# A change to a kernel

A Trainium2 kernel in raw Bass. Each change is traced through the code before it is run; then its result is given, and at the end why.

## The inputs

From the reference program:

~~~python
kernel_name = 'mk_flamingo_gated_d2_seqx_r4_c5b442'
~~~

The reference program's inputs, by name, type and shape:

~~~text
x: float32 [32, 256, 256]
ctx_1024: float32 [32, 77, 256]
g_xattn: float32 [2]
g_ffn: float32 [2]
L0_xattn_wq: float32 [256, 256]
L0_xattn_bq: float32 [256]
L0_xattn_wk: float32 [256, 256]
L0_xattn_bk: float32 [256]
L0_xattn_wv: float32 [256, 256]
L0_xattn_bv: float32 [256]
L0_xattn_wo: float32 [256, 256]
L0_xattn_bo: float32 [256]
L0_ffn_gate_weight: float32 [16, 256]
L0_ffn_We_gate: float32 [16, 256, 128]
L0_ffn_We_up: float32 [16, 256, 128]
L0_ffn_We_down: float32 [16, 128, 256]
L0_ffn_Ws_gate: float32 [256, 256]
L0_ffn_Ws_up: float32 [256, 256]
L0_ffn_Ws_down: float32 [256, 256]
L1_xattn_Wq: float32 [256, 256]
L1_xattn_Wk: float32 [256, 256]
L1_xattn_Wv: float32 [256, 256]
L1_xattn_Wo: float32 [256, 256]
L1_ffn_w1: float32 [1024, 256]
L1_ffn_conv_w: float32 [1024, 1, 3]
L1_ffn_conv_b: float32 [1024]
L1_ffn_w2: float32 [256, 1024]
~~~

## The kernel

This version passes the check below. Parts that the changes do not touch are left out, as marked.

~~~python
from contextlib import ExitStack
import numpy as np
import concourse.bass as bass
from concourse import mybir
F32 = mybir.dt.float32
F16 = mybir.dt.float16
F32R = mybir.dt.float32r
I32 = mybir.dt.int32
U32 = mybir.dt.uint32
ALU = mybir.AluOpType
ACT = mybir.ActivationFunctionType
AX = mybir.AxisListType
P = 128
BATCH, SEQ, D, CTX = 32, 256, 256, 77
# ... lines 15 to 23 left out
TPB = SEQ // P
TILES = BATCH * TPB
E, TOPK, INTER = 16, 2, 128
INTER_S = 256
HID = 1024
HC = HID // P
PAIRS = TILES * P * TOPK
MT_TILES = ((PAIRS - E) // P + E + 1) // 2 * 2
EPS = 1e-5
MAGIC = 12582912.0
OFF16 = 1536.0
# ... lines 35 to 66 left out
def repeat(ap, dims):
    return bass.AP(ap.tensor, ap.offset, [list(ap.ap[0])] + [list(d) for d in dims])
def build(nc, a, out):
    ctx = ExitStack()
    with ctx:
        def sb(name, shape, dt=F32):
            return ctx.enter_context(nc.sbuf_tensor(name, shape, dt))
# ... lines 74 to 79 left out
        def const(name):
            c, n = CONST[name]
            return cst[:, c:c + n]
        ident = const("ident")
        ones = const("ones")
        ident16 = sb("ident16", [P, P], F16)
# ... lines 86 to 89 left out
        tg = sb("tg", [P, 4])
        carrier = sb("carrier", [P, 1])
        carrier2 = sb("carrier2", [P, 1])
        half_neg = sb("half_neg", [P, TPB])
        w_att = sb("w_att", [P, 4, 2, D])
        w_gate = sb("w_gate", [P, 2, E])
        stat_m = sb("stat_m", [P, TILES, 1])
        stat_r = sb("stat_r", [P, TILES, 1])
        top = sb("top", [P, TILES, TOPK])
        pos = sb("pos", [P, TOPK, TILES])
# ... lines 100 to 112 stand in the diff
            name = name if isinstance(name, str) else name[0]
            if name not in s:
                s[name] = sem(name)
            return s[name]
        def wait(eng, name, value):
            if isinstance(value, int) and value <= 0:
                return
            if not isinstance(name, str) and name[1] == 1:
                value = value + PER_LAYER[name[0]]
            eng.wait_ge(S(name), value)
# ... lines 123 to 125 left out
        PER_LAYER.update((n, BATCH) for n in ("var", "rstd", "xn", "xnT_mm", "xnT", "k_mm", "kTh", "kTl", "kBh", "kBl", "v_mm", "vB",
                                              "q_mm", "qh", "ql", "mxT_mm", "mxT", "oT_mm", "oT", "proj", "x_out"))
# ... lines 128 to 134 left out
        def wait_alone(eng, name, value):
            wait(eng, name, value)
            if eng is nc.gpsimd:
                eng.tensor_tensor(carrier2[:], half_neg[:, 0:1], half_neg[:, 0:1], ALU.add)
            else:
                eng.memset(carrier[:], 0.0)
        def slots(eng, n, body, unroll=2, tail=1):
            turns = n // unroll
            for i in range(unroll):
                body(i, i)
            with eng.Fori(1, turns - tail) as j:
                for u in range(unroll):
                    body(unroll * j + u, u)
            for i in range(n - tail * unroll, n):
                body(i, i % unroll)
        def staged(eng, n, unroll, stages):
            def body(j, u):
                for lead, f in stages:
                    if not isinstance(j, int) or 0 <= j + lead < n:
                        f(j + lead, (u + lead) % unroll)
            for j in range(-max(lead for lead, _ in stages), 0):
                body(j, j % unroll)
            slots(eng, n, body, unroll=unroll, tail=2)
        def nth(i, par, per, unroll=2):
            return (i - par + unroll) * (per // unroll)
        def last(i, n):
            return isinstance(i, int) and i == n - 1
        def early(i, n):
            return isinstance(i, int) and i < n
# ... lines 164 to 166 left out
        def _(sp):
            sp.dma_start(cst[:], a["consts"]).then_inc(S("const_in"), 16)
            sp.dma_start(head_rows_in[:], a["head_rows"]).then_inc(S("head_rows_in"), 16)
            sp.dma_start(bias[:], a["bias_T"]).then_inc(S("small_in"), 16)
            sp.dma_start(bo_row[:], bass.AP(a["bo"].tensor, 0, [[0, P], [1, D]])).then_inc(S("small_in"), 16)
# ... lines 172 to 177 stand in the diff
            act.wait_ge(S("small_in"), SMALL)
            act.activation(tg[:], gates[:], ACT.Tanh).then_inc(S("tanh"), 1)
        @part("vector")
        def _(dve):
            dve.wait_ge(S("const_in"), 16)
            dve.tensor_copy(ident16[:], ident).then_inc(S("ident16"), 1)
            dve.wait_ge(S("head_rows_in"), 16)
            dve.tensor_copy(minus_head[:], head_rows_in[:]).then_inc(S("ident16"), 1)
            dve.wait_ge(S("tanh"), 1)
            dve.tensor_scalar(bo_row[:], bo_row[:], tg[:, 0:1], None, ALU.mult).then_inc(S("bo_gated"), 1)
        @part("gpsimd")
        def _(pool):
            pool.memset(half_neg[:], -0.5).then_inc(S("half_neg"), 1)
            pool.memset(zeros[:], 0.0).then_inc(S("zeros"), 1)
# ... lines 192 to 195 left out
        def attention(L):
# ... lines 197 to 246 left out
            def _(sp):
                if L == 1:
                    wait(sp, ("proj", 0), BATCH)
                    for r in range(RING):
                        sp.wait_ge(S(f"y_out{r}"), 16 * MT_TILES // RING)
# ... lines 252 to 254 left out
                if L == 0:
                    sp.wait_ge(S("ident16"), 2)
                def load(i, par):
# ... lines 258 to 262 left out
                    if L == 0:
                        if not early(i, 2):
                            wait(sp, q("bn"), 2 * (i - 1))
                        sp.dma_start(x[:, bass.ds(TPB * i, TPB), :],
                                     a["x"].rearrange("(t p) d -> p t d", p=P)[:, bass.ds(TPB * i, TPB), :]
                                     ).then_inc(S(f"x_in{par}"), 16)
                    if L == 0:
                        if early(i, 1):
                            sp.wait_ge(S("zeros"), 1)
                            for u, n in enumerate(("Ws_gate", "Ws_up")):
                                sp.dma_start(w_sgu[:, :, u], a[n].rearrange("(k p) n -> p k n", p=P)
# ... lines 274 to 282 stand in the diff
                def maxima_T(i, par):
                    wait(pe, q("mx"), 8 * i + 8)
                    wait(pe, q("kTl"), i + 1)
                    if router and not early(i, 2):
                        wait(pe, "el", i - 1)
                    for t in range(TPB):
                        mm = pe.transpose(kb[:, 256 + t * P:256 + (t + 1) * P], mx[:, t, :], ident)
# ... lines 290 to 301 left out
                def project(i, par):
                    wait(pe, q("oT"), i + 1)
                    wait(pe, q("ql"), i + 2 if not last(i, BATCH) else i + 1)
# ... lines 305 to 309 left out
                def scores_T(i, par):
# ... lines 311 to 313 left out
                    for g in range(CH):
                        if g >= 2:
                            wait(pe, q("exp"), 5 * i + g - 1)
                        for u in range(2):
# ... lines 318 to 320 left out
                            high, low = (kb_[par][:, hf, c * P:(c + 1) * P] for kb_ in (kBh, kBl))
# ... lines 322 to 326 left out
                def project_kqv(i, par):
# ... lines 328 to 338 left out
                    if not early(i, 2):
                        wait(pe, q("x_out"), i - 1)
# ... lines 341 to 382 left out
                def router_T(i, par):
                    wait(pe, "xn2", i + 1)
                    wait(pe, q("xnT"), min(i + 3, BATCH) if isinstance(i, int) else i + 3)
# ... lines 386 to 390 left out
                def router_logits(i, par):
                    wait(pe, "x2T", i + 1)
                    wait(pe, q("kTl"), min(i + 3, BATCH) if isinstance(i, int) else i + 3)
# ... lines 394 to 416 left out
                if L == 1:
                    pe.wait_ge(S("ye"), MT_TILES)
# ... lines 419 to 427 left out
                def body(i, par):
                    maxima_T(i, par)
                    if not last(i, BATCH):
                        tokens_T(i + 1, 1 - par)
                    if not early(i, 1):
                        project(i - 1, 1 - par)
                    scores_T(i, par)
                    if not last(i, BATCH):
                        project_kqv(i + 1, 1 - par)
                    interleaved(i, par)
                    if router and not early(i, 1):
                        router_T(i - 1, 1 - par)
                        router_logits(i - 1, 1 - par)
                    output_T(i, par)
# ... lines 442 to 447 left out
            def _(act):
# ... lines 449 to 502 left out
                def router_exp(i):
# ... lines 504 to 506 left out
                    act.activation(el[:].rearrange("p a b -> p (a b)"), kb[:, 256:256 + TPB * E], ACT.Exp,
                                   scale=-1.0).then_inc(S("el"), 1)
                tokens_T(0)
                keys_queries(0, 0)
                def body(i, par):
                    maxima_T(i)
                    if not last(i, BATCH):
                        tokens_T(i + 1)
                    exps(i)
                    if not last(i, BATCH):
                        keys_queries(i + 1, 1 - par)
                    if router and not early(i, 1):
                        router_copy(i - 1)
                        router_exp(i - 1)
                    output_T(i)
# ... lines 522 to 526 left out
            def _(dve):
# ... lines 528 to 533 left out
                def stat(i, par):
# ... lines 535 to 560 left out
                def keys_queries(i, par):
                    wait(dve, q("kTh"), i + 1)
                    for hf in range(HALF):
                        o, h, r = kTl[:, hf, :], kTh[:, hf, :].bitcast(F32), kb[:, hf * CTX:(hf + 1) * CTX]
                        if L == 0:
                            ins = dve.scalar_tensor_tensor(o, r, bias[:, 1, hf:hf + 1], h, ALU.add, ALU.subtract)
                        else:
                            ins = dve.tensor_tensor(o, r, h, ALU.subtract)
                    ins.then_inc(S(q("kTl")), 1)
                    wait(dve, q("qh"), i + 1)
                    for hf in range(HALF):
                        o, h, r = ql[par][:, hf, :], qh[par][:, hf, :].bitcast(F32), pj[:, hf * SEQ:(hf + 1) * SEQ]
                        if L == 0:
                            ins = dve.scalar_tensor_tensor(o, r, bias[:, 0, hf:hf + 1], h, ALU.add, ALU.subtract)
                        else:
                            ins = dve.tensor_tensor(o, r, h, ALU.subtract)
# ... lines 577 to 582 left out
                def largest(i, n):
                    t, g = divmod(n, 4)
                    wait(dve, q("s_mm"), 8 * i + n + 1)
                    if n == 0 and not early(i, 1):
                        wait(dve, q("mxT_mm"), i)
                    dve.tensor_reduce(mx[:, t, 4 * g:4 * g + 4],
                                      sc[n % 2][:, 0:4 * CTX].rearrange("p (h k) -> p h k", h=4),
                                      AX.X, ALU.max).then_inc(S(q("mx")), 1)
# ... lines 591 to 599 left out
                def residual(i):
                    wait(dve, q("proj"), i + 1)
                    if L == 0:
                        wait(dve, "x_bias", i + 1)
                    for t in range(TPB):
                        ins = dve.scalar_tensor_tensor(tile(i, t), pj[:, t * D:(t + 1) * D], tg[:, L:L + 1], tile(i, t),
                                                       ALU.mult, ALU.add)
                    ins.then_inc(S(q("x_out")), 1)
# ... lines 608 to 624 left out
                    dve.tensor_copy(stat_m[:, bass.ds(TPB * i, TPB), :], mv2[:, :, 0:1]).then_inc(S("stat"), 1)
# ... lines 626 to 656 left out
                def body(i, par):
# ... lines 658 to 661 left out
                    ahead = not (isinstance(i, int) and i >= BATCH - 2)
# ... lines 663 to 686 left out
            def _(pool):
# ... lines 688 to 694 left out
                def rsqrt(i):
                    wait(pool, q("var"), i + 1)
                    pool.tensor_tensor(rstd[:], var[:], half_neg[:], ALU.pow).then_inc(S(q("rstd")), 1)
                def spread(i, par):
                    for src, dst, name in ((kTh, kBh, "kBh"), (kTl, kBl, "kBl")):
# ... lines 700 to 702 left out
                        for hf in range(HALF):
                            ins = pool.tensor_tensor(dst[par][:, hf, 0:ROWS].rearrange("p (h k) -> p h k", h=HH),
# ... lines 705 to 707 left out
                def add_bias(i):
                    wait(pool, q("xn"), i + 1)
                    xt = x[:, bass.ds(TPB * i, TPB), :]
# ... lines 711 to 715 left out
                def gather(i, par):
# ... lines 717 to 721 left out
                    for t in range(TPB):
                        for k in range(TOPK):
                            n = TOPK * t + k
                            pool.indirect_dma_start(
                                yg[par][:, n, :], None, slot_y[:],
                                bass.IndirectOffsetOnAxis(ap=idx[par][:, n:n + 1], axis=0)).then_inc(S(f"yg{par}"), 16)
# ... lines 728 to 739 left out
                def body(i, par):
                    if router and not early(i, 1):
                        wait(pool, "var2", i)
                        pool.tensor_tensor(rstd2[:], var2[:], half_neg[:], ALU.pow).then_inc(S("rstd2"), 1)
                    ahead = not (isinstance(i, int) and i >= BATCH - 2)
                    if ahead:
                        rsqrt(i + 2)
                        if L == 0:
                            add_bias(i + 2)
                    if not last(i, BATCH):
                        spread(i + 1, 1 - par)
                    if combine and ahead and not (isinstance(i, int) and i + 3 >= BATCH):
                        gather(i + 3, 1 - par)
# ... lines 753 to 761 left out
        both = rb("both", [P, TILES, E])
# ... lines 763 to 774 left out
        def _(pe):
            pe.wait_ge(S("both"), 1)
            for b in range(2):
                r = both[:].rearrange("p t e -> p (t e)")[:, 512 * b:512 * (b + 1)]
                pe.matmul(banks[b][:], ones, r, start=True, stop=True).then_inc(S("counts"), 1)
                pe.matmul(banks[2 + b][:], const("before"), r, start=True, stop=True).then_inc(S("counts"), 1)
        @part("vector")
        def _(dve):
            step = [0]
            def done(ins):
                step[0] += 1
                ins.then_inc(S("route"), 1)
                dve.wait_ge(S("route"), step[0])
            dve.wait_ge(S("hot"), TOPK * BATCH)
            dve.tensor_tensor(both[:], hot[:, 0], hot[:, 1], ALU.add).then_inc(S("both"), 1)
# ... lines 790 to 817 left out
            for b in range(2):
                o = other[:].rearrange("p t e -> p (t e)")[:, 512 * b:512 * (b + 1)]
                ins = dve.tensor_tensor(o, o, banks[2 + b][:], ALU.add)
# ... lines 821 to 845 left out
        def bk(par, n):
            return banks[4 * par + n]
        @part("gpsimd")
        def _(pool):
            pool.wait_ge(S("routed"), 1)
            pool.wait_ge(S("zero_out"), 16 * BATCH)
            def scatter(i, par):
                if not early(i, 2):
                    wait(pool, f"sent{par}", nth(i, par, 64) - 64)
                pool.tensor_copy(sidx[par][:].rearrange("p (t k) -> p k t", k=TOPK),
                                 slot[:, :, bass.ds(TPB * i, TPB)]).then_inc(S("sidx"), 1)
                wait(pool, "xb", i + 1)
                wait_alone(pool, "sidx", i + 1)
                for t in range(TPB):
                    for k in range(TOPK):
                        n = TOPK * t + k
                        pool.indirect_dma_start(slot_x[:], bass.IndirectOffsetOnAxis(ap=sidx[par][:, n:n + 1], axis=0),
                                                xb[par][:, t, :], None).then_inc(S(f"sent{par}"), 16)
# ... lines 864 to 869 stand in the diff
                    wait(dve, "xsT_mm", i - 1)
                for t in range(TPB):
                    xt = x[:, bass.ds(TPB * i + t, 1), :].rearrange("p a b -> p (a b)")
                    ins = dve.tensor_scalar(xb[par][:, t, :], xt, stat_m[:, bass.ds(TPB * i + t, 1), 0],
                                            stat_r[:, bass.ds(TPB * i + t, 1), 0], ALU.subtract, ALU.mult)
                ins.then_inc(S("xb"), 1)
            def gated(i, par):
# ... lines 877 to 880 left out
                dve.tensor_tensor(hs[par][:].rearrange("p k n -> p (k n)"), sg[par][:].rearrange("p k n -> p (k n)"),
                                  bk(par, 2)[:], ALU.mult).then_inc(S("hs"), 1)
            def residual(i, par):
                wait(dve, "sd_mm", i + 1)
                for t in range(TPB):
                    xt = x[:, bass.ds(TPB * i + t, 1), :].rearrange("p a b -> p (a b)")
                    ins = dve.scalar_tensor_tensor(xt, bk(par, 3)[:, t * D:(t + 1) * D], tg[:, 2:3], xt,
                                                   ALU.mult, ALU.add)
                ins.then_inc(S("xs_out"), 1)
# ... lines 890 to 896 stand in the diff
                residual(i, par)
                if not last(i, BATCH):
                    gated(i + 1, 1 - par)
            slots(dve, BATCH, body)
        @part("scalar")
        def _(act):
            act.wait_ge(S("routed"), 1)
            def half(i, par):
# ... lines 905 to 907 left out
                act.activation(xsT[par][:].rearrange("p k n -> p (k n)"), bk(par, 0)[:], ACT.Copy).then_inc(S("xsT"), 1)
# ... lines 909 to 911 left out
                act.activation(sg[par][:].rearrange("p k n -> p (k n)"), bk(par, 1)[:], ACT.Silu).then_inc(S("sg"), 1)
            slots(act, BATCH, half)
        @part("tensor")
        def _(pe):
# ... lines 916 to 936 left out
            def down(i, par):
# ... lines 938 to 940 left out
                for t in range(TPB):
                    for k in range(2):
                        mm = pe.matmul(bk(par, 3)[:, t * D:(t + 1) * D], hs[par][:, k, t * P:(t + 1) * P],
                                       w_sdn[:, k, :], start=k == 0, stop=k == 1)
# ... lines 945 to 950 stand in the diff
                    gate_up(i + 1, 1 - par)
                down(i, par)
            slots(pe, BATCH, body)
        @part("sync")
        def _(sp):
# ... lines 956 to 963 left out
            def load(j, r):
                if not early(j, RING):
                    wait(sp, "xeT_mm", j - RING + 1)
                sp.dma_start(xe[r][:], slot_x[bass.ds(j * P, P), :]).then_inc(S(f"xe{r}"), 16)
            def store(j, r):
                wait(sp, "ye", j + 1)
                sp.dma_start(slot_y[bass.ds(j * P, P), :], ye[r][:]).then_inc(S(f"y_out{r}"), 16)
            staged(sp, MT_TILES, RING, [(7, load), (0, store)])
        @part("tensor")
        def _(pe):
# ... lines 974 to 992 left out
            def turn_h(j, r):
# ... lines 994 to 996 left out
                pe.transpose(bk(r % 2, 3)[:, 0:P], he[r % 2][:], ident).then_inc(S("heT_mm"), 1)
# ... lines 998 to 1006 left out
        def _(act):
            def copy_x(j, r):
# ... lines 1009 to 1011 left out
                act.activation(xeT[r % 2][:].rearrange("p k n -> p (k n)"), bk(r % 2, 0)[:, 0:2 * P],
                               ACT.Copy).then_inc(S("xeT"), 1)
            def silu(j, r):
                wait(act, "gu_mm", j + 1)
                if not early(j, 2):
                    wait(act, "he", j - 1)
                act.activation(ge[r % 2][:], bk(r % 2, 1)[:, 0:INTER], ACT.Silu).then_inc(S("ge"), 1)
            staged(act, MT_TILES, RING, [(2, silu), (3, copy_x)])
        @part("vector")
        def _(dve):
            def gated(j, r):
# ... lines 1023 to 1025 left out
                dve.tensor_tensor(he[r % 2][:], ge[r % 2][:], bk(r % 2, 1)[:, INTER:2 * INTER],
                                  ALU.mult).then_inc(S("he"), 1)
            def copy_h(j, r):
# ... lines 1029 to 1031 left out
                dve.tensor_copy(heT[r % 2][:], bk(r % 2, 3)[:, 0:P]).then_inc(S("heT"), 1)
            def copy_y(j, r):
# ... lines 1034 to 1036 left out
                dve.tensor_copy(ye[r][:], bk(r % 2, 2)[:, 0:D]).then_inc(S("ye"), 1)
            staged(dve, MT_TILES, RING, [(2, gated), (1, copy_h), (0, copy_y)])
        rt.close()
        moe.close()
        att = ExitStack()
        attention(1)
        att.close()
# ... lines 1044 to 1080 stand in the diff
                             x[:, bass.ds(TPB * i, TPB), :]).then_inc(S("out"), 16)
            slots(sp, BATCH, store)
# ... lines 1083 to 1194 stand in the diff
                wait(act, "bsc", i + 1)
                if not early(i, 1):
                    wait(act, "q2T_mm", 2 * i)
                for t in range(TPB):
                    for b in range(2):
# ... lines 1200 to 1303 stand in the diff
            def run(eng, name=name):
                for f in programs[name]:
                    f(eng)
            engine(run)
def kernel(**inputs):
# ... lines 1309 to 1332 left out
    ins = {n: nc.dram_tensor("in_" + n, v.shape, mybir.dt.from_np(v.dtype), kind="ExternalInput").ap()
# ... lines 1334 to 1338 left out
~~~

## The check

Each version is built for the chip and then run in the instruction-level simulator with its race detector on. The run must end, and the outputs must be finite and agree with the reference within bounds. A version can fail by a data race, a semaphore race, a deadlock, NaN or inf, wrong values, a read of memory that it has not written, or a refusal by the build. The simulator fills memory that was never written with NaN and refuses most reads of bytes that still belong to an earlier tile. The race detector takes semaphore waits and drains, with what follows from them, as order. Queue order serves between TensorE's matmuls and transposes, except in the row-tile case below; on another engine it does not order a compute instruction's write after an earlier compute instruction's read, whatever the distance. It also counts as data races, when nothing orders them, two engines on one PSUM bank and 32-partition quadrant, reads included; two matmuls from different row tiles of one tiling mode into one bank and quadrant; and two Pool instructions in which different Q7 cores both read or both write the same 16 partitions, the cores being counted from each operand's start partition. A wait on an engine's compute instruction covers its earlier compute instructions. Most reads of SBUF or PSUM bytes last written under another tensor's name are refused, padding included.

## Change 1, to the kernel above

~~~diff
--- before.py
+++ after.py
@@ -100,13 +100,19 @@
         slot = sb("slot", [P, TOPK, TILES], I32)
         mix = sb("mix", [P, TOPK, TILES])
         expert_of = sb("expert_of", [1, MT_TILES], I32)
+        w1q = sb("w1q", [P, 2, HID], F32R)
+        w2q = sb("w2q", [P, HC, D], F16)
+        cw, cb = sb("cw", [P, HC, 3]), sb("cb", [P, HC])
+        wback = sb("wback", [P, 2])
         moe = ExitStack()
         def mb(name, shape, dt=F32):
             return moe.enter_context(nc.sbuf_tensor(name, shape, dt))
+        w1r, w2r = mb("w1r", [P, 2, HID]), mb("w2r", [P, HC, D])
+        wsum, wmean, wscale = mb("wsum", [P, 2]), mb("wmean", [P, 2]), mb("wscale", [P, 2])
         w_sgu = mb("w_sgu", [P, 2, 2, INTER_S])
         w_sdn = mb("w_sdn", [P, 2, D])
         hot = mb("hot", [P, TOPK, TILES, E])
-        zeros = mb("zeros", [P, MT_TILES * D // BATCH])
+        zeros = mb("zeros", [P, MT_TILES * D // BATCH // 2])
         banks = [ctx.enter_context(nc.psum_tensor(f"bank{i}", [P, 512], F32)) for i in range(8)]
         s = {}
         def S(name):
@@ -172,6 +178,8 @@
             sp.dma_start(gates[:, 0:2], bass.AP(a["g_xattn"].tensor, 0, [[0, P], [1, 2]])).then_inc(S("small_in"), 16)
             sp.dma_start(gates[:, 2:4], bass.AP(a["g_ffn"].tensor, 0, [[0, P], [1, 2]])).then_inc(S("small_in"), 16)
             sp.dma_start(w_gate[:], a["gate_wT"].rearrange("(k p) e -> p k e", p=P)).then_inc(S("small_in"), 16)
+            sp.dma_start(cw[:], a["conv_w"]).then_inc(S("ffn_in"), 16)
+            sp.dma_start(cb[:], a["conv_b"]).then_inc(S("ffn_in"), 16)
         SMALL = 5 * 16
         @part("scalar")
         def _(act):
@@ -274,9 +282,11 @@
                                              ).then_inc(S("moe_in"), 16)
                             sp.dma_start(w_sdn[:], a["Ws_down"].rearrange("(k p) n -> p k n", p=P)
                                          ).then_inc(S("moe_in"), 16)
+                            sp.dma_start(w1r[:], a["w1T"].rearrange("(k p) n -> p k n", p=P)).then_inc(S("ffn_in"), 16)
+                            sp.dma_start(w2r[:], a["w2T"].rearrange("(c p) n -> p c n", p=P)).then_inc(S("ffn_in"), 16)
                         rows = MT_TILES * D // BATCH
                         sp.dma_start(slot_x.rearrange("(p t) d -> p (t d)", p=P)[:, bass.ds(rows * i, rows)],
-                                     zeros[:]).then_inc(S("zero_out"), 16)
+                                     repeat(zeros[:], [[0, 2], [1, rows // 2]])).then_inc(S("zero_out"), 16)
                 slots(sp, BATCH, load)
             @part("tensor")
             def _(pe):
@@ -864,6 +874,28 @@
             slots(pool, BATCH, scatter)
         @part("vector")
         def _(dve):
+            def ternary_sums():
+                dve.wait_ge(S("ffn_in"), 64)
+                for n, r in enumerate((w1r, w2r)):
+                    dve.tensor_reduce(wsum[:, n:n + 1], r[:].rearrange("p a b -> p (a b)"), AX.X, ALU.add,
+                                      apply_absolute_value=True).then_inc(S("wsum"), 1)
+            def ternary_weights():
+                step = [0]
+                def done(ins):
+                    step[0] += 1
+                    ins.then_inc(S("prep"), 1)
+                    dve.wait_ge(S("prep"), step[0])
+                dve.wait_ge(S("wmean_mm"), 1)
+                dve.tensor_scalar(wmean[:], bk(0, 3)[:, 0:2], 1.0 / (D * HID), 1e-5, ALU.mult, ALU.max).then_inc(S("wmean"), 1)
+                dve.wait_ge(S("wmean"), 1)
+                done(dve.reciprocal(wscale[:], wmean[:]))
+                done(dve.tensor_copy(wback[:], wmean[:]))
+                done(dve.tensor_scalar(wback[:, 1:2], wback[:, 1:2], tg[:, 3:4], None, ALU.mult))
+                for n, (r, w) in enumerate(((w1r, w1q), (w2r, w2q))):
+                    r2, w2 = r[:].rearrange("p a b -> p (a b)"), w[:].rearrange("p a b -> p (a b)")
+                    done(dve.tensor_scalar(r2, r2, wscale[:, n:n + 1], MAGIC, ALU.mult, ALU.add))
+                    done(dve.tensor_scalar(r2, r2, MAGIC, 1.0, ALU.subtract, ALU.min))
+                    done(dve.tensor_scalar(w2, r2, -1.0, None, ALU.max))
             def norm(i, par):
                 if not early(i, 2):
                     wait(dve, f"sent{par}", nth(i, par, 64) - 64)
@@ -890,7 +922,9 @@
             dve.wait_ge(S("stat"), 2 * BATCH)
             norm(0, 0)
             norm(1, 1)
+            ternary_sums()
             gated(0, 0)
+            ternary_weights()
             def body(i, par):
                 if not (isinstance(i, int) and i >= BATCH - 2):
                     norm(i + 2, par)
@@ -945,6 +979,9 @@
                 mm.then_inc(S("sd_mm"), 1)
             turn(0, 0)
             gate_up(0, 0)
+            pe.wait_ge(S("wsum"), 2)
+            pe.matmul(bk(0, 3)[:, 0:2], ones, wsum[:], start=True, stop=True).then_inc(S("wmean_mm"), 1)
+            pe.wait_ge(S("wmean"), 1)
             def body(i, par):
                 if not last(i, BATCH):
                     turn(i + 1, 1 - par)
@@ -1044,37 +1081,27 @@
         fd = ExitStack()
         def fb(name, shape, dt=F32):
             return fd.enter_context(nc.sbuf_tensor(name, shape, dt))
-        w1r, w2r = fb("w1r", [P, 2, HID]), fb("w2r", [P, HC, D])
-        w1q, w2q = fb("w1q", [P, 2, HID], F16), fb("w2q", [P, HC, D], F16)
-        wsum, wmean, wscale = fb("wsum", [P, 2]), fb("wmean", [P, 2]), fb("wscale", [P, 2])
-        wback = fb("wback", [P, 2])
         ones16, moff16 = fb("ones16", [P, P], F16), fb("moff16", [P, P], F16)
-        off1 = fb("off1", [P, HC])
         w2sum = fb("w2sum", [P, D], F16)
-        cw, cb = fb("cw", [P, HC, 3]), fb("cb", [P, HC])
         dst_, dmv = fb("dst_", [P, TPB, 6]), fb("dmv", [P, TPB, 2])
         dvar, drstd = fb("dvar", [P, TPB]), fb("drstd", [P, TPB])
         dxn = [fb(f"dxn{i}", [P, TPB, D]) for i in (0, 1)]
-        am, asc, ainv = fb("am", [P, TPB]), [fb(f"asc{i}", [P, TPB]) for i in (0, 1)], fb("ainv", [P, TPB])
-        diag = [fb(f"diag{i}", [P, TPB, P]) for i in (0, 1)]
+        am = fb("am", [P, TPB])
+        asc, ainv = ([fb(f"{n}{i}", [P, TPB]) for i in (0, 1)] for n in ("asc", "ainv"))
         q1 = fb("q1", [P, TPB, D], F16)
-        q1T = [fb(f"q1T{i}", [P, 2, SEQ], F16) for i in (0, 1)]
-        inv_row = [fb(f"inv_row{i}", [P, SEQ]) for i in (0, 1)]
-        hsc = fb("hsc", [P, HC, SEQ + 2])
+        xq = fb("xq", [P, TPB, D])
+        xqh, xql = ([fb(f"{n}{i}", [P, 2, SEQ], F32R) for i in (0, 1)] for n in ("xqh", "xql"))
+        left = fb("left", [P, HC, SEQ])
         cv = [fb(f"cv{i}", [P, HC, SEQ]) for i in (0, 1)]
         bm, bm1 = fb("bm", [P, TPB, 2]), fb("bm1", [P, TPB])
         bsc, binv = fb("bsc", [P, TPB]), fb("binv", [P, TPB])
         q2 = fb("q2", [P, TPB, HID], F16)
         q2T = fb("q2T", [P, TPB, HC, P], F16)
+        h_bank = ((1, 2, 3, 1), (2, 3, 1, 2))
         def b16(n):
             return banks[n][:].bitcast(F16)
         @part("sync")
         def _(sp):
-            wait(sp, ("x_out", 1), BATCH)
-            sp.dma_start(w1r[:], a["w1T"].rearrange("(k p) n -> p k n", p=P)).then_inc(S("ffn_in"), 16)
-            sp.dma_start(w2r[:], a["w2T"].rearrange("(c p) n -> p c n", p=P)).then_inc(S("ffn_in"), 16)
-            sp.dma_start(cw[:], a["conv_w"]).then_inc(S("ffn_in"), 16)
-            sp.dma_start(cb[:], a["conv_b"]).then_inc(S("ffn_in"), 16)
             def store(i, par):
                 wait(sp, "y2", i + 1)
                 sp.dma_start(out.rearrange("(t p) d -> p t d", p=P)[:, bass.ds(TPB * i, TPB), :],
@@ -1083,112 +1110,116 @@
             sp.wait_ge(S("out"), 16 * BATCH)
         @part("vector")
         def _(dve):
-            step = [0]
-            def done(ins):
-                step[0] += 1
-                ins.then_inc(S("prep"), 1)
-                dve.wait_ge(S("prep"), step[0])
-            dve.tensor_copy(ones16[:], ones)
-            dve.tensor_copy(moff16[:], const("minus_off"))
-            dve.memset(hsc[:, :, 0:1], 0.0)
-            dve.memset(hsc[:, :, SEQ + 1:], 0.0).then_inc(S("ffn_const"), 1)
-            dve.wait_ge(S("ffn_in"), 64)
-            dve.tensor_reduce(wsum[:, 0:1], w1r[:].rearrange("p a b -> p (a b)"), AX.X, ALU.add,
-                              apply_absolute_value=True).then_inc(S("wsum"), 1)
-            dve.tensor_reduce(wsum[:, 1:2], w2r[:].rearrange("p a b -> p (a b)"), AX.X, ALU.add,
-                              apply_absolute_value=True).then_inc(S("wsum"), 1)
-            dve.wait_ge(S("wmean_mm"), 1)
-            done(dve.tensor_scalar(wmean[:], banks[0][:, 0:2], 1.0 / (D * HID), 1e-5, ALU.mult, ALU.max))
-            done(dve.reciprocal(wscale[:], wmean[:]))
-            done(dve.tensor_scalar(wback[:], wmean[:], 1.0 / 127.0, None, ALU.mult))
-            done(dve.tensor_scalar(wback[:, 1:2], wback[:, 1:2], tg[:, 3:4], None, ALU.mult))
-            for n, (r, w) in enumerate(((w1r, w1q), (w2r, w2q))):
-                r2, w2 = r[:].rearrange("p a b -> p (a b)"), w[:].rearrange("p a b -> p (a b)")
-                done(dve.tensor_scalar(r2, r2, wscale[:, n:n + 1], MAGIC, ALU.mult, ALU.add))
-                done(dve.tensor_scalar(r2, r2, MAGIC, 1.0, ALU.subtract, ALU.min))
-                done(dve.tensor_scalar(w2, r2, -1.0, None, ALU.max))
-            dve.memset(carrier[:], 0.0).then_inc(S("ternary"), 1)
-            dve.wait_ge(S("wsums_mm"), 2)
-            dve.tensor_scalar(off1[:], banks[1][:, 0:HC], OFF16, None, ALU.mult).then_inc(S("offs"), 1)
-            dve.tensor_copy(w2sum[:], banks[2][:, 0:D]).then_inc(S("offs"), 1)
-            dve.wait_ge(S("offs"), 2)
-            def front(i, par):
+            def stat(i, par):
                 for t in range(TPB):
                     xt = x[:, bass.ds(TPB * i + t, 1), :].rearrange("p a b -> p (a b)")
                     dve.bn_stats(dst_[:, t, :], xt).then_inc(S("dbn"), 1)
                 wait_alone(dve, "dbn", 2 * i + 2)
                 for t in range(TPB):
                     dve.bn_aggr(dmv[:, t, :], dst_[:, t, :]).then_inc(S("dmv"), 1)
-                wait_alone(dve, "dmv", 2 * i + 2)
+                wait(dve, "dmv", 2 * i + 2)
                 dve.tensor_scalar(dvar[:], dmv[:, :, 1], EPS, None, ALU.add).then_inc(S("dvar"), 1)
+            def front(i, par):
                 wait(dve, "drstd", i + 1)
                 if not early(i, 2):
                     wait(dve, "q1", i - 1)
-                    wait(dve, "ib_mm", i - 1)
                 for t in range(TPB):
                     xt = x[:, bass.ds(TPB * i + t, 1), :].rearrange("p a b -> p (a b)")
                     ins = dve.tensor_scalar(dxn[par][:, t, :], xt, dmv[:, t, 0:1], drstd[:, t:t + 1], ALU.subtract, ALU.mult)
                 ins.then_inc(S("dxn"), 1)
                 wait(dve, "dxn", i + 1)
                 dve.tensor_reduce(am[:], dxn[par][:], AX.X, ALU.max, apply_absolute_value=True).then_inc(S("am"), 1)
-                wait(dve, "am", 3 * i + 1)
-                dve.tensor_scalar(am[:], am[:], 1e-5, None, ALU.max).then_inc(S("am"), 1)
-                wait(dve, "am", 3 * i + 2)
-                dve.tensor_scalar(ainv[:], am[:], wback[:, 0:1], None, ALU.mult).then_inc(S("ainv"), 1)
-                dve.reciprocal(am[:], am[:]).then_inc(S("am"), 1)
-                wait(dve, "am", 3 * i + 3)
-                dve.tensor_scalar(asc[par][:], am[:], 127.0, None, ALU.mult).then_inc(S("asc"), 1)
+                wait(dve, "am", 2 * i + 1)
+                dve.tensor_scalar(am[:], am[:], 1e-5, 1.0 / 127.0, ALU.max, ALU.mult).then_inc(S("am"), 1)
+                wait(dve, "am", 2 * i + 2)
+                dve.reciprocal(asc[par][:], am[:]).then_inc(S("asc"), 1)
+                dve.tensor_scalar(ainv[par][:], am[:], wback[:, 0:1], None, ALU.mult).then_inc(S("ainv"), 1)
+            def scaled(i, par):
                 wait(dve, "ainv", i + 1)
-                for t in range(TPB):
-                    ins = dve.tensor_scalar(diag[par][:, t, :], ident, ainv[:, t:t + 1], None, ALU.mult)
-                ins.then_inc(S("diag"), 1)
-            def rescale(i, par):
-                wait(dve, "inv_row", i + 1)
+                wait(dve, "q1", i + 1)
                 if not early(i, 1):
-                    wait(dve, "mid", 8 * i)
-                for c in range(HC):
-                    if c % 2 == 0:
-                        wait(dve, "h_mm", 4 * i + c // 2 + 1)
-                    ins = dve.scalar_tensor_tensor(hsc[:, c, 1:SEQ + 1], banks[2 + c // 2 % 2][:, c % 2 * SEQ:(c % 2 + 1) * SEQ],
-                                                   off1[:, c:c + 1], inv_row[par][:], ALU.subtract, ALU.mult)
-                    ins.then_inc(S("hsc"), 1)
-            def taps(i, par):
-                for c in range(HC):
-                    wait(dve, "mid", 8 * i + c + 1)
-                    dve.scalar_tensor_tensor(cv[par][:, c, :], hsc[:, c, 0:SEQ], cw[:, c, 0:1], cv[par][:, c, :],
+                    wait(dve, "xqT_mm", i)
+                for t in range(TPB):
+                    ins = dve.tensor_scalar(xq[:, t, :], q1[:, t, :], OFF16, ainv[par][:, t:t + 1], ALU.subtract, ALU.mult)
+                ins.then_inc(S("xq"), 1)
+            def low(i, par):
+                wait(dve, "xqh", i + 1)
+                dve.tensor_tensor(xql[par][:].rearrange("p k n -> p (k n)"), banks[0][:],
+                                  xqh[par][:].rearrange("p k n -> p (k n)").bitcast(F32), ALU.subtract).then_inc(S("xql"), 1)
+            def taps(i, par, b):
+                wait(dve, "mid", 8 * i + 2 * b + 2)
+                for c in (2 * b, 2 * b + 1):
+                    hb = banks[h_bank[par][b]][:, c % 2 * SEQ:(c % 2 + 1) * SEQ]
+                    dve.scalar_tensor_tensor(cv[par][:, c, 0:SEQ - 1], hb[:, 1:SEQ], cw[:, c, 2:3], cv[par][:, c, 0:SEQ - 1],
                                              ALU.mult, ALU.add).then_inc(S("tap"), 1)
-                for c in range(HC):
-                    wait(dve, "tap", 16 * i + c + 1)
-                    dve.scalar_tensor_tensor(cv[par][:, c, :], hsc[:, c, 2:SEQ + 2], cw[:, c, 2:3], cv[par][:, c, :],
-                                             ALU.mult, ALU.add).then_inc(S("tap"), 1)
-            def largest(i, par):
-                for t in range(TPB):
-                    for b in range(2):
-                        wait(dve, "gT_mm", 4 * i + 2 * t + b + 1)
-                        dve.tensor_reduce(bm[:, t, b:b + 1], banks[4 + 2 * t + b][:], AX.X, ALU.max,
-                                          apply_absolute_value=True).then_inc(S("bm"), 1)
-                wait(dve, "bm", 8 * i + 4)
-                dve.tensor_tensor(bm1[:], bm[:, :, 0], bm[:, :, 1], ALU.max).then_inc(S("bm"), 1)
-                wait(dve, "bm", 8 * i + 5)
-                dve.tensor_scalar(bm1[:], bm1[:], 1e-5, None, ALU.max).then_inc(S("bm"), 1)
-                wait(dve, "bm", 8 * i + 6)
-                dve.tensor_scalar(binv[:], bm1[:], wback[:, 1:2], None, ALU.mult).then_inc(S("bm"), 1)
-                dve.reciprocal(bm1[:], bm1[:]).then_inc(S("bm"), 1)
-                wait(dve, "bm", 8 * i + 8)
-                dve.tensor_scalar(bsc[:], bm1[:], 127.0, None, ALU.mult).then_inc(S("bsc"), 1)
-            def copy_q2(i, par):
-                for t in range(TPB):
-                    wait(dve, "q2T_mm", 2 * i + t + 1)
-                    if t == 0 and not early(i, 1):
-                        wait(dve, "y2_mm", 2 * i)
-                    dve.tensor_copy(q2T[:, t].rearrange("p c n -> p (c n)"), b16(4 + 2 * t)).then_inc(S("q2T"), 1)
-            def residual(i, par):
-                for t in range(TPB):
-                    wait(dve, "y2_mm", 2 * i + t + 1)
-                    xt = x[:, bass.ds(TPB * i + t, 1), :].rearrange("p a b -> p (a b)")
-                    ins = dve.scalar_tensor_tensor(xt, banks[5 + 2 * t][:, 0:D], binv[:, t:t + 1], xt, ALU.mult, ALU.add)
-                ins.then_inc(S("y2"), 1)
-            staged(dve, BATCH, 2, [(0, largest), (1, rescale), (0, copy_q2), (1, taps), (0, residual), (2, front)])
+            def largest(i, b):
+                for t in range(TPB):
+                    wait(dve, "gT_mm", 4 * i + 2 * b + t + 1)
+                    dve.tensor_reduce(bm[:, t, b:b + 1], banks[4 + 2 * t + b][:], AX.X, ALU.max,
+                                      apply_absolute_value=True).then_inc(S("bm"), 1)
+            def scales(i, par):
+                wait(dve, "bm", 4 * i + 4)
+                dve.scalar_tensor_tensor(bm1[:], bm[:, :, 0], 1e-5, bm[:, :, 1], ALU.max, ALU.max).then_inc(S("bmax"), 1)
+                wait(dve, "bmax", i + 1)
+                dve.tensor_scalar(bm1[:], bm1[:], 1.0 / 127.0, None, ALU.mult).then_inc(S("bm127"), 1)
+                wait(dve, "bm127", i + 1)
+                dve.reciprocal(bsc[:], bm1[:]).then_inc(S("bsc"), 1)
+                dve.tensor_scalar(binv[:], bm1[:], wback[:, 1:2], None, ALU.mult).then_inc(S("binv"), 1)
+            def copy_q2(i, t):
+                wait(dve, "q2T_mm", 2 * i + t + 1)
+                if t == 0 and not early(i, 1):
+                    wait(dve, "y2_mm", 2 * i)
+                dve.tensor_copy(q2T[:, t].rearrange("p c n -> p (c n)"), b16(4 + 2 * t)).then_inc(S("q2T"), 1)
+            def residual(i, t):
+                wait(dve, "y2_mm", 2 * i + t + 1)
+                wait(dve, "binv", i + 1)
+                xt = x[:, bass.ds(TPB * i + t, 1), :].rearrange("p a b -> p (a b)")
+                ins = dve.scalar_tensor_tensor(xt, banks[5 + 2 * t][:, 0:D], binv[:, t:t + 1], xt, ALU.mult, ALU.add)
+                if t == 1:
+                    ins.then_inc(S("y2"), 1)
+            dve.tensor_copy(ones16[:], ones)
+            dve.tensor_copy(moff16[:], const("minus_off"))
+            dve.memset(left[:, :, 0:1], 0.0).then_inc(S("ffn_const"), 1)
+            stat(0, 0)
+            front(0, 0)
+            scaled(0, 0)
+            dve.wait_ge(S("w2sum_mm"), 1)
+            dve.tensor_copy(w2sum[:], banks[4][:, 0:D]).then_inc(S("w2sum"), 1)
+            low(0, 0)
+            stat(1, 1)
+            front(1, 1)
+            scaled(1, 1)
+            for b in range(4):
+                taps(0, 0, b)
+            low(1, 1)
+            stat(2, 0)
+            taps(1, 1, 0)
+            def body(i, par):
+                mid, ahead = not last(i, BATCH), not (isinstance(i, int) and i >= BATCH - 2)
+                if ahead:
+                    front(i + 2, par)
+                if mid:
+                    taps(i + 1, 1 - par, 1)
+                for b in range(2):
+                    largest(i, b)
+                scales(i, par)
+                if ahead:
+                    scaled(i + 2, par)
+                if mid:
+                    taps(i + 1, 1 - par, 2)
+                if not (isinstance(i, int) and i >= BATCH - 3):
+                    stat(i + 3, 1 - par)
+                if ahead:
+                    low(i + 2, par)
+                copy_q2(i, 0)
+                if mid:
+                    taps(i + 1, 1 - par, 3)
+                copy_q2(i, 1)
+                for t in range(TPB):
+                    residual(i, t)
+                if ahead:
+                    taps(i + 2, par, 0)
+            slots(dve, BATCH, body, tail=2)
         @part("scalar")
         def _(act):
             def quant2(i, par):
@@ -1200,104 +1231,158 @@
                         ins = act.activation(q2[:, t, 512 * b:512 * (b + 1)], banks[4 + 2 * t + b][:], ACT.Copy,
                                              scale=bsc[:, t:t + 1], bias=OFF16)
                     ins.then_inc(S("q2"), 1)
-            def middle(i, par):
-                if not early(i, 2):
+            def taps(i, par, b):
+                wait(act, "h_mm", 4 * i + b + 1)
+                if b == 0 and not early(i, 2):
                     wait(act, "gT_mm", 4 * (i - 1))
-                for c in range(HC):
-                    wait(act, "hsc", 8 * i + c + 1)
-                    act.activation(cv[par][:, c, :], hsc[:, c, 1:SEQ + 1], ACT.Identity, scale=cw[:, c, 1:2],
+                for c in (2 * b, 2 * b + 1):
+                    hb = banks[h_bank[par][b]][:, c % 2 * SEQ:(c % 2 + 1) * SEQ]
+                    act.activation(left[:, c, 1:SEQ], hb[:, 0:SEQ - 1], ACT.Copy, scale=cw[:, c, 0:1])
+                    act.activation(cv[par][:, c, :], hb, ACT.Identity, scale=cw[:, c, 1:2],
                                    bias=cb[:, c:c + 1]).then_inc(S("mid"), 1)
-            def silu(i, par):
-                for h in range(2):
-                    wait(act, "tap", 16 * i + 12 + 4 * h)
-                    o = cv[par][:, 4 * h:4 * h + 4, :].rearrange("p c n -> p (c n)")
-                    act.activation(o, o, ACT.Silu).then_inc(S("silu"), 1)
+            def silu(i, par, h):
+                wait(act, "conv", 4 * i + 2 * h + 2)
+                o = cv[par][:, 4 * h:4 * h + 4, :].rearrange("p c n -> p (c n)")
+                act.activation(o, o, ACT.Silu).then_inc(S("silu"), 1)
             def quant1(i, par):
                 wait(act, "asc", i + 1)
-                wait(act, "dxn", i + 1)
                 if not early(i, 1):
-                    wait(act, "q1T_mm", i)
+                    wait(act, "xq", i)
                 for t in range(TPB):
                     ins = act.activation(q1[:, t, :], dxn[par][:, t, :], ACT.Copy, scale=asc[par][:, t:t + 1], bias=OFF16)
                 ins.then_inc(S("q1"), 1)
-            def copies(i, par):
-                wait(act, "q1T_mm", i + 1)
+            def high(i, par):
+                wait(act, "xqT_mm", i + 1)
                 if not early(i, 2):
                     wait(act, "h_mm", 4 * (i - 1))
-                act.activation(q1T[par][:].rearrange("p k n -> p (k n)"), b16(0)[:, 0:2 * SEQ], ACT.Copy).then_inc(S("q1T"), 1)
-                wait(act, "ib_mm", i + 1)
-                if not early(i, 2):
-                    wait(act, "hsc", 8 * (i - 1))
-                act.activation(inv_row[par][:], banks[1][:, 0:SEQ], ACT.Copy).then_inc(S("inv_row"), 1)
-            act.wait_ge(S("offs"), 2)
-            staged(act, BATCH, 2, [(0, quant2), (1, middle), (1, silu), (2, quant1), (2, copies)])
+                act.activation(xqh[par][:].rearrange("p k n -> p (k n)"), banks[0][:], ACT.Copy).then_inc(S("xqh"), 1)
+            act.wait_ge(S("ffn_const"), 1)
+            quant1(0, 0)
+            high(0, 0)
+            quant1(1, 1)
+            for b in range(4):
+                taps(0, 0, b)
+            high(1, 1)
+            silu(0, 0, 0)
+            taps(1, 1, 0)
+            silu(0, 0, 1)
+            def body(i, par):
+                mid, ahead = not last(i, BATCH), not (isinstance(i, int) and i >= BATCH - 2)
+                if mid:
+                    taps(i + 1, 1 - par, 1)
+                if ahead:
+                    quant1(i + 2, par)
+                if mid:
+                    taps(i + 1, 1 - par, 2)
+                quant2(i, par)
+                if ahead:
+                    high(i + 2, par)
+                if mid:
+                    taps(i + 1, 1 - par, 3)
+                    silu(i + 1, 1 - par, 0)
+                if ahead:
+                    taps(i + 2, par, 0)
+                if mid:
+                    silu(i + 1, 1 - par, 1)
+            slots(act, BATCH, body)
         @part("gpsimd")
         def _(pool):
             def rsqrt(i, par):
                 wait(pool, "dvar", i + 1)
                 pool.tensor_tensor(drstd[:], dvar[:], half_neg[:], ALU.pow).then_inc(S("drstd"), 1)
-            slots(pool, BATCH, rsqrt)
+            def taps(i, par, b):
+                wait(pool, "tap", 8 * i + 2 * b + 2)
+                c = cv[par][:, 2 * b:2 * b + 2, :]
+                pool.tensor_tensor(c, c, left[:, 2 * b:2 * b + 2, :], ALU.add).then_inc(S("conv"), 1)
+            rsqrt(0, 0)
+            rsqrt(1, 1)
+            for b in range(4):
+                taps(0, 0, b)
+            rsqrt(2, 0)
+            taps(1, 1, 0)
+            def body(i, par):
+                if not last(i, BATCH):
+                    taps(i + 1, 1 - par, 1)
+                    taps(i + 1, 1 - par, 2)
+                if not (isinstance(i, int) and i >= BATCH - 3):
+                    rsqrt(i + 3, 1 - par)
+                if not last(i, BATCH):
+                    taps(i + 1, 1 - par, 3)
+                if not (isinstance(i, int) and i >= BATCH - 2):
+                    taps(i + 2, par, 0)
+            slots(pool, BATCH, body, tail=2)
         @part("tensor")
         def _(pe):
-            pe.wait_ge(S("wsum"), 2)
-            pe.matmul(banks[0][:, 0:2], ones, wsum[:], start=True, stop=True).then_inc(S("wmean_mm"), 1)
-            pe.wait_ge(S("ternary"), 1)
             pe.wait_ge(S("ffn_const"), 1)
             for c in range(HC):
-                for k in range(2):
-                    mm = pe.matmul(banks[1][:, c:c + 1], w1q[:, k, c * P:(c + 1) * P], ones16[:, 0:1],
-                                   start=k == 0, stop=k == 1)
-            mm.then_inc(S("wsums_mm"), 1)
-            for c in range(HC):
-                mm = pe.matmul(banks[2][:, 0:D], ones16[:], w2q[:, c, :], start=c == 0, stop=c == HC - 1)
-            mm.then_inc(S("wsums_mm"), 1)
-            pe.wait_ge(S("offs"), 2)
+                mm = pe.matmul(banks[4][:, 0:D], ones16[:], w2q[:, c, :], start=c == 0, stop=c == HC - 1)
+            mm.then_inc(S("w2sum_mm"), 1)
             def front(i, par):
-                wait(pe, "q1", i + 1)
+                wait(pe, "xq", i + 1)
                 if not early(i, 1):
-                    wait(pe, "q1T", i)
-                    wait(pe, "inv_row", i)
+                    wait(pe, "xql", i)
                 for t in range(TPB):
                     for k in range(2):
-                        mm = pe.transpose(b16(0)[:, k * SEQ + t * P:k * SEQ + (t + 1) * P],
-                                          q1[:, t, k * P:(k + 1) * P], ident16[:])
-                mm.then_inc(S("q1T_mm"), 1)
-                wait(pe, "diag", i + 1)
-                pe.matmul(banks[1][:, 0:SEQ], ones, diag[par][:].rearrange("p t n -> p (t n)"),
-                          start=True, stop=True).then_inc(S("ib_mm"), 1)
-            def hidden(i, par):
-                wait(pe, "q1T", i + 1)
-                for b in range(4):
-                    if b >= 2 or not early(i, 1):
-                        wait(pe, "hsc", 8 * i + 2 * b - 2)
-                    for c in (2 * b, 2 * b + 1):
+                        mm = pe.transpose(banks[0][:, k * SEQ + t * P:k * SEQ + (t + 1) * P],
+                                          xq[:, t, k * P:(k + 1) * P], ident)
+                mm.then_inc(S("xqT_mm"), 1)
+            def hidden(i, par, b):
+                if b == 0:
+                    wait(pe, "xql", i + 1)
+                if b == 3 or not early(i, 1):
+                    wait(pe, "tap", 8 * i + (((-2, 0, 0, 2), (-4, -2, 0, 2))[par][b]))
+                for c in (2 * b, 2 * b + 1):
+                    for n, part_ in enumerate((xqh, xql)):
                         for k in range(2):
-                            mm = pe.matmul(banks[2 + b % 2][:, c % 2 * SEQ:(c % 2 + 1) * SEQ], w1q[:, k, c * P:(c + 1) * P],
-                                           q1T[par][:, k, :], start=k == 0, stop=k == 1)
-                    mm.then_inc(S("h_mm"), 1)
+                            mm = pe.matmul(banks[h_bank[par][b]][:, c % 2 * SEQ:(c % 2 + 1) * SEQ], w1q[:, k, c * P:(c + 1) * P],
+                                           part_[par][:, k, :], start=n == 0 and k == 0, stop=n == 1 and k == 1)
+                mm.then_inc(S("h_mm"), 1)
             def turn_g(i, par):
-                if not early(i, 1):
+                if early(i, 1):
+                    pe.wait_ge(S("w2sum"), 1)
+                else:
                     wait(pe, "y2", i)
-                for t in range(TPB):
-                    for b in range(2):
-                        wait(pe, "silu", 2 * i + b + 1)
+                for b in range(2):
+                    wait(pe, "silu", 2 * i + b + 1)
+                    for t in range(TPB):
                         for c in range(4):
                             mm = pe.transpose(banks[4 + 2 * t + b][:, c * P:(c + 1) * P],
                                               cv[par][:, 4 * b + c, t * P:(t + 1) * P], ident)
                         mm.then_inc(S("gT_mm"), 1)
-            def second(i, par):
+            def turn_q2(i, par):
                 for t in range(TPB):
                     wait(pe, "q2", 2 * i + t + 1)
                     for c in range(HC):
                         mm = pe.transpose(b16(4 + 2 * t)[:, c * P:(c + 1) * P], q2[:, t, c * P:(c + 1) * P], ident16[:])
                     mm.then_inc(S("q2T_mm"), 1)
+            def second(i, par):
                 for t in range(TPB):
                     wait(pe, "q2T", 2 * i + t + 1)
                     o = banks[5 + 2 * t][:, 0:D]
                     for c in range(HC):
                         pe.matmul(o, q2T[:, t, c, :], w2q[:, c, :], start=c == 0, stop=False)
                     pe.matmul(o, moff16[:], w2sum[:], start=False, stop=True).then_inc(S("y2_mm"), 1)
-            staged(pe, BATCH, 2, [(0, turn_g), (1, hidden), (0, second), (2, front)])
+            front(0, 0)
+            for b in range(3):
+                hidden(0, 0, b)
+            front(1, 1)
+            hidden(0, 0, 3)
+            hidden(1, 1, 0)
+            def body(i, par):
+                mid, ahead = not last(i, BATCH), not (isinstance(i, int) and i >= BATCH - 2)
+                if mid:
+                    for b in (1, 2):
+                        hidden(i + 1, 1 - par, b)
+                turn_g(i, par)
+                if ahead:
+                    front(i + 2, par)
+                if mid:
+                    hidden(i + 1, 1 - par, 3)
+                turn_q2(i, par)
+                if ahead:
+                    hidden(i + 2, par, 0)
+                second(i, par)
+            slots(pe, BATCH, body)
         fd.close()
         for name, engine in (("sync", block.sync), ("scalar", block.scalar), ("vector", block.vector),
                              ("gpsimd", block.gpsimd), ("tensor", block.tensor)):
~~~

### Trace

1. Hunks in order.
- Allocations: `w1q` (now F32R), `w2q`, `cw`, `cb`, `wback` become permanent. `w1r`, `w2r`, `wsum`, `wmean`, `wscale` move into `moe`. `zeros` is halved.
- Startup sync: `cw` and `cb` loads, `ffn_in`.
- Attention 0 sync: `w1r` and `w2r` loads; the zero store reads `zeros` through `repeat`.
- Shared-expert DVE: `ternary_sums`, `ternary_weights`.
- Shared-expert PE: wsum matmul into `bk(0, 3)`.
- FFN allocations: `diag`, `inv_row`, `hsc`, `q1T` go; `xq`, `xqh`, `xql`, `left`, `h_bank` come; the sync loads and their `x_out` wait go.
- FFN DVE, ACT, Pool and PE programs are rewritten.

2. Zero store. PAIRS = 16384 and MT_TILES = 144, so rows = 144*256/32 = 1152. `zeros` has 576 columns; `[[0, 2], [1, rows // 2]]` reads 1152 elements. The Trainium skill allows a DMA source to repeat. The destination view is [P, 1152] and the source [P, 2, 576], equal in elements; whether the builder wants equal shapes is not shown. The wait on `zeros` stays.

3. Loads. `ffn_in` receives 4*16 = 64, and DVE waits for 64, the full total, so no partial count is taken. `w1r` and `w2r` are allocated at the start of `moe`, with no earlier tenant shown there.

4. Bank 3 in the shared-expert phase. Is it free? DVE read it as `banks[2 + b]` in routing; PE issues the matmul after `wsum` 2, a later DVE increment. DVE reads it after `wmean_mm`, and PE enters `down(0)` only after `pe.wait_ge(S("wmean"), 1)`. DVE does `gated(0, 0)` before `ternary_weights`, and PE has issued `gate_up(0, 0)` before its wsum wait, so no cycle forms.

5. Ternary values. Each step after the one that writes `wmean` passes through `done`, whose wait orders the next. The reductions of `w1r` and `w2r` are covered by wsum, then wmean_mm, before the in-place writes. `wback` no longer has 1/127; `am` and `bm1` now carry it, so ainv = am/127*wmean and asc = 127/am. `binv` follows likewise. The scales agree.

6. Removed waits. The old DVE program waited `ffn_in`, which followed `x_out` BATCH. Is x unordered now? `stat(0, 0)` reads tiles 0 and 1, whose attention increment x_out 1 was waited by PE, and DVE later waited PE's `proj`. The final residual is covered by the DVE's own dbn waits, long before tiles 62 and 63 are read. The first writes into the FFN allocation come on DVE after `proj` 32, downstream of the printed attention consumers. PE's bank 4 write waits `ffn_const`.

7. DVE statistics. am gets two increments per item: waits 2i+1 and 2i+2 match. `dvar` and `drstd` are single: stat(n+1) follows front(n), which waited drstd and dxn. `dmv` is covered the same way. `dxn[par]` and `asc[par]` wait q1 i-1, meaning quant1(i-2). `ainv[par]` was read by scaled(i-2); scaled(i-1) waits xqT_mm i-1, and PE had waited xq i-1. Closed.

8. Activation path. `q1` is rewritten after `xq` i, and `xq` after `xqT_mm` i. Four 128-column fp32 transposes fill bank 0 exactly, 2 KiB. ACT reads it before `xqh`, DVE reads after, PE rewrites after `xql` i. ACT's high(i) waits h_mm 4(i-1), protecting `xqh[par]`, and `xql[par]` through xqh. `low` has one PSUM input. Both matmul operands are F32R and written as such; the ternary weights are exact and high plus low restores xq closely.

9. Hidden banks. Item 0: 1, 2, 3, 1. Item 1: 2, 3, 1, 2.
- (0,3) waits tap 2, releasing bank 1 from (0,0).
- (1,0) waits 4, (1,1) waits 6, (1,2) waits 8: the previous users are (0,1), (0,2), (0,3).
- (1,3) waits 10, the release by (1,0).
- (2,0) waits 14 for (1,2); (2,1) waits 16 for (1,3); (2,2) waits 16, past the 12 of (1,1); (2,3) waits 18.

Item 30 gives 238, 240, 240, 242 by the same formula. DVE's tap follows both of the block's ACT `mid` increments, so ACT and DVE never share the bank. The second column group's start clears bits only after the first group stopped.

10. Convolution. ACT writes left[1:256] = h[0:255]*cw0 and cv = h*cw1+cb; DVE adds h[1:256]*cw2 to cv[0:255]; Pool adds `left`. Zero padding is right at both ends. Is single-buffered `left` overwritten early? taps(i+2, 0) follows silu(i+1, 0), which waited conv 4(i+1)+2; blocks 1 to 3 of the next item follow silu(i+1, 1), which waited 4(i+1)+4. In the prologue silu(0,0,0) precedes taps(1,1,0). `cv[par]` reuse waits gT_mm 4(i-1), all of turn_g(i-2). Pool touches only SBUF, and both operands start at partition 0.

11. Second quantization. PE writes gT in order b, then t, matching 4i+2b+t+1. `bm` is reread after bmax; `bm1` is protected because residual waits binv. `bsc` is rewritten after q2T_mm, which implies q2. `binv` is rewritten after gT_mm, whose PE waited y2. Banks 4 and 6 are overwritten after q2; banks 5 and 7 after q2T. Turn_g(0) waits w2sum; later ones wait y2 i.

12. Deadlock, prologue. PE sums w2q, runs front(0), then hidden(0,0) waits xql 1, which DVE reaches after copying bank 4. ACT runs quant1(1) before taps(0), so xq 2 arrives and front(1) goes. hidden(0,3) needs tap 2; ACT taps(0,0) needs only h_mm 1. Then mid 8, tap 8, high(1), xql 2, hidden(1,0) and h_mm 5 follow.

13. Body 0. DVE front(2) needs drstd 3, from stat(2). taps(1,1) needs mid 12, from h_mm 6. scaled(2) needs q1 3, issued before ACT's quant2. taps(1,2) needs mid 14, from h_mm 7, which PE issues before turn_g. low(2) needs high(2) after quant2, whose bsc is already produced. PE hidden(1,3) needs tap 10, ready. hidden(2,0) needs tap 14 and xql 3, both ahead of DVE's copies. DVE taps(2,0) needs ACT after silu(1,0), conv 6; Pool supplies it before rsqrt(3), and dvar 4 precedes. No cycle.

14. Ends. DVE and Pool use tail 2: loop items are 2 to 27, so stat(i+3) reaches 30, and item 28 calls stat(31). ACT and PE loop to 29, with i+2 = 31. Items 30 and 31 drop the ahead work, and 31 drops mid. Counts total 256 taps, 128 convs and 32 y2.

15. Space. Persistent memory grows by 8+4 KiB and a little; `moe` grows by about 16 KiB less 2304 bytes. The other allocations are left out, so no total forms. The new `moe` layout also changes what attention 1 overlays; its sync waits all of `y_out`, but its first DVE waits are not printed.

16. Weighing. No printed line yields a fault. The riskiest new access is ACT's write of single-buffered `left`, closed by `wait(act, "conv", 4 * i + 2 * h + 2)` placed before the next item's taps. What remains is unseen: the SBUF total and acceptance of the reshaped zero source. The forecast is a pass.

Verdict before the run: it passes the check (chance of passing: 79 in 100).

### Result

The version passed the check.

## Why change 1 passed

A near version failed with a data race:

~~~text
PsumBankConflict: PSUM bank conflict (core 0): DVE READ(bank1) and the earlier Activation READ(bank1) both use PSUM bank 1, partitions 0-31, and nothing orders them: the earlier instruction is Activation instruction #1162 and engine DVE is only synchronized with Activation instructions through #1160.
Prior Instruction I-1045 : ACT Activation out=[dt.float32@cv0_set+256:[[2048, 128], [1, 256]]] in=[dt.float32@bank1_set+256:[[512, 128], [1, 256]], dt.float32@cb_set+1:[[8, 128], [1, 1]], dt.float32@cw_set+4:[[24, 128], [1, 1]], 0] func=ActivationFunctionType.Identity  update:S[mid]++1
[cut]
~~~

From that version to this one:

~~~diff
--- before.py
+++ after.py
@@ -1148,6 +1148,6 @@
                                   xqh[par][:].rearrange("p k n -> p (k n)").bitcast(F32), ALU.subtract).then_inc(S("xql"), 1)
             def taps(i, par, b):
+                wait(dve, "mid", 8 * i + 2 * b + 2)
                 for c in (2 * b, 2 * b + 1):
-                    wait(dve, "mid", 8 * i + c + 1)
                     hb = banks[h_bank[par][b]][:, c % 2 * SEQ:(c % 2 + 1) * SEQ]
                     dve.scalar_tensor_tensor(cv[par][:, c, 0:SEQ - 1], hb[:, 1:SEQ], cw[:, c, 2:3], cv[par][:, c, 0:SEQ - 1],
~~~

The easiest place to break is the direct reading of `h_bank` PSUM by two engines. ACT reads each half twice, for `left` and for `cv`, and DVE reads it for the third tap. Both halves of a block share one bank. DVE's `wait(dve, "mid", 8 * i + 2 * b + 2)` before the loop over `c` makes ACT finish both halves first.

The near version waited `8 * i + c + 1` inside the loop. For item 0, c = 0 that is mid 1, while ACT may still be reading columns 256 to 511 of bank 1. The message names ACT's Identity on `bank1_set+256` with `cb_set+1`, which is c = 1. Its `update:S[mid]++1` is the second increment. DVE is synchronized only through #1160, likely the c = 0 Identity, and the conflict is with #1162. Item 0 now waits for mid 2.

The rule is in the stated check, the message and the Trainium skill's PSUM page: two engines may not use one bank and quadrant together, reads included, even at disjoint columns. In the other direction, PE's `tap` table and ACT's `h_mm` wait keep later ACT reads behind DVE's.

On a chip. No chip run of this version is shown, and a pass in the simulator leaves that open.

The trace in hindsight. The forecast was right. Step 9 decided it: "DVE's tap follows both of the block's ACT `mid` increments". That is the line the near version lacked. Its tap waits recount correctly: 2 for (0,3); 4, 6, 8, 10 for item 1; 14, 16, 16, 18 for item 2; 238, 240, 240, 242 for item 30. Step 16 ranked `left` as riskiest, though the bank sharing of step 9 is where the near version failed. One word of step 11 is wrong: `bm` is not reread after bmax but rewritten, by the next item's `largest`, and the order it relies on holds. 

The pass settles the doubts of steps 2 and 15: the repeated `zeros` source is accepted and SBUF holds the allocations. Steps 3, 6 and 15 rested partly on left-out lines about earlier tenants and attention's waits; the checker found no fault there.

To carry over. When a change lets ScalarE and VectorE both read matmul output straight from PSUM, check that the wait covers the other engine's last access to the whole bank, not only to the columns about to be read.
